# A change to a kernel

A Trainium2 kernel in raw Bass. Each change is traced through the code before it is run; then its result is given, and at the end why.

## The inputs

From the reference program:

~~~python
kernel_name = 'mk_adaln_d2_jaxref_r4_ce3a7d'
~~~

The reference program's inputs, by name, type and shape:

~~~text
L0_attn_x: float32 [8, 1024, 256]
L0_attn_Wq: float32 [256, 256]
L0_attn_bq: float32 [256]
L0_attn_Wk: float32 [256, 256]
L0_attn_bk: float32 [256]
L0_attn_Wv: float32 [256, 256]
L0_attn_bv: float32 [256]
L0_attn_Wo: float32 [256, 256]
L0_attn_bo: float32 [256]
L0_attn_Wpk: float32 [256, 256]
L0_attn_bpk: float32 [256]
L0_attn_Wpq: float32 [256, 256]
L0_attn_bpq: float32 [256]
L0_attn_rel_emb: float32 [256, 256]
L0_ffn_w_gate: float32 [704, 256]
L0_ffn_w_up: float32 [704, 256]
L0_ffn_w_down: float32 [256, 704]
L0_c: float32 [8, 256]
L0_wmod: float32 [256, 1536]
L1_attn_in_proj_w: float32 [2, 1024, 256]
L1_attn_conv_w: float32 [2, 512, 4]
L1_attn_conv_b: float32 [2, 512]
L1_attn_x_proj_w: float32 [2, 48, 512]
L1_attn_dt_proj_w: float32 [2, 512, 16]
L1_attn_dt_proj_b: float32 [2, 512]
L1_attn_A_log: float32 [2, 512, 16]
L1_attn_Dskip: float32 [2, 512]
L1_attn_out_proj_w: float32 [2, 256, 512]
L1_attn_ln_w: float32 [2, 256]
L1_attn_ln_b: float32 [2, 256]
L1_ffn_w_gate: float32 [704, 256]
L1_ffn_w_up: float32 [704, 256]
L1_ffn_w_down: float32 [256, 704]
L1_c: float32 [8, 256]
L1_wmod: float32 [256, 1536]
~~~

## The kernel

This version passes the check below. Parts that the changes do not touch are left out, as marked.

~~~python
import math
import concourse.bass as bass
from concourse import mybir
from contextlib import ExitStack
FP32 = mybir.dt.float32
BF16 = mybir.dt.bfloat16
U32 = mybir.dt.uint32
ALU = mybir.AluOpType
ACT = mybir.ActivationFunctionType
AX = mybir.AxisListType
P = 128
D = 256
# ... lines 13 to 17 left out
IC = INNER // P
STATE = 16
# ... lines 20 to 25 left out
EPS = 1e-5
# ... lines 27 to 29 left out
BANK = 512
def ge(eng, sem, value):
    if not (isinstance(value, int) and value <= 0):
        eng.wait_ge(sem, value)
# ... lines 34 to 39 left out
    def plus(self, k):
        return Tile(self.j + (self.u + k) // 2, (self.u + k) % 2)
class Steps:
    def __init__(self, eng, sem, base=0):
        self.eng, self.sem, self.base, self.n = eng, sem, base, 0
    def issued(self, ins):
        ins.then_inc(self.sem, 1)
        self.n += 1
    def wait(self):
        self.eng.wait_ge(self.sem, self.base + self.n)
    def __call__(self, ins):
        self.issued(ins)
        self.wait()
# ... lines 53 to 56 left out
    for step, src, out, tmp, amax, scale, inv, rows, width in jobs:
        step.issued(v.tensor_reduce(amax, blocks(src), axis=AX.X, op=ALU.max, apply_absolute_value=True))
    for step, src, out, tmp, amax, scale, inv, rows, width in jobs:
        step.wait()
        step.issued(v.tensor_scalar(scale, amax, 1.0 / 6.0, 1e-12, ALU.mult, ALU.max))
    for step, src, out, tmp, amax, scale, inv, rows, width in jobs:
        step.wait()
        step.issued(v.tensor_scalar(amax, scale, 1.0 + 2.0 ** -22, None, ALU.mult))
    for step, src, out, tmp, amax, scale, inv, rows, width in jobs:
        step.wait()
        step.issued(v.reciprocal(inv, amax))
    for step, src, out, tmp, amax, scale, inv, rows, width in jobs:
# ... lines 69 to 71 left out
    for step, src, out, tmp, amax, scale, inv, rows, width in jobs:
        step.wait()
        step.issued(v.tensor_scalar(tmp.bitcast(U32), out.bitcast(U32), 0x7F800000, None, ALU.bitwise_and))
    for step, src, out, tmp, amax, scale, inv, rows, width in jobs:
        step.wait()
        step.issued(v.tensor_scalar(tmp, tmp, 1.0, 1.5 * 2.0 ** 22, ALU.max, ALU.mult))
    for step, src, out, tmp, amax, scale, inv, rows, width in jobs:
        step.wait()
        step.issued(v.tensor_tensor(out, out, tmp, ALU.add))
    for step, src, out, tmp, amax, scale, inv, rows, width in jobs:
# ... lines 82 to 111 left out
        scale = ctx.enter_context(nc.sbuf_tensor(f"{name}_scale", [P, wide // BLOCK], FP32))
# ... lines 113 to 116 left out
        ready = ctx.enter_context(nc.semaphore(f"{name}_ready"))
# ... lines 118 to 171 left out
        def sb(n, shape, dt=FP32):
            return ctx.enter_context(nc.sbuf_tensor(f"{name}_{n}", shape, dt))
        def sem(n):
            sems.append(ctx.enter_context(nc.semaphore(f"{name}_{n}")))
            return sems[-1]
# ... lines 177 to 264 left out
def position_tables(nc, relT, relT_back, w_pk, w_pq, b_pk, b_pq, scale, split_dram,
                    key_ext, query_ext, key_edge, query_edge, head_mask, table_dram):
    sems = []
    with ExitStack() as ctx:
        def sb(n, shape, dt=FP32):
            return ctx.enter_context(nc.sbuf_tensor(f"pos_{n}", shape, dt))
        def sem(n):
            sems.append(ctx.enter_context(nc.semaphore(f"pos_{n}")))
            return sems[-1]
        rel = sb("rel", [P, 2, DC, EXT])
        w = sb("w", [P, 2, DC, D])
        bias = sb("bias", [P, 2, DC])
# ... lines 277 to 342 left out
        def _(dve):
            step = Steps(dve, s_chain)
            ge(dve, s_mask, 3)
            for k, edge, ends in ((0, key_edge, (0, EXT - 2)), (1, query_edge, (EXT - 2, 0))):
                for f in range(DC):
# ... lines 348 to 351 left out
                    for j, (to, width, first) in enumerate(DIFFERENCES[k]):
                        at = ends[j if k == 0 else 1 - j]
# ... lines 354 to 360 left out
def attention_stage(nc, x, columns, wqT, wkT, wvT, bq, bk, bv, scale, ident, key_edge, query_edge,
# ... lines 362 to 367 left out
    with ExitStack() as ctx:
        def sb(n, shape, dt=FP32):
            return ctx.enter_context(nc.sbuf_tensor(f"st_{n}", shape, dt))
        def pb(n, shape, dt=FP32):
            return ctx.enter_context(nc.psum_tensor(f"st_{n}", shape, dt))
        def sem(n):
            sems.append(ctx.enter_context(nc.semaphore(f"st_{n}")))
            return sems[-1]
        w = sb("w", [P, 3, DC, D])
        bias = sb("bias", [P, 2, DC])
# ... lines 378 to 381 left out
        mv = sb("mv", [P, TT, 2])
        spare = sb("spare", [P, 1])
        rstd = sb("rstd", [P, 2, TT])
        half = sb("half", [P, TT])
# ... lines 386 to 477 left out
        def _(dve):
            ge(dve, s_w, 16 * 6)
            ge(dve, s_vpad, 2)
            def batch(b):
# ... lines 482 to 502 left out
                for side in range(2):
                    for f in range(DC):
                        for g in range(NH):
                            k = (side * DC + f) * NH + g
                            cols = slice(g * BANK, (g + 1) * BANK)
# ... lines 508 to 512 left out
                    for g in range(NH):
                        cols = slice(g * BANK, (g + 1) * BANK)
# ... lines 515 to 570 left out
        def _(act):
# ... lines 572 to 574 left out
            def batch(b):
# ... lines 576 to 585 left out
                for side in range(2):
                    for f in range(DC):
                        for g in range(NH):
                            k = (side * DC + f) * NH + g
                            ge(act, s_qk, b * NPROJ + k + 1)
                            nc.scalar.activation(full[:, side, f, g * BANK:(g + 1) * BANK], qk_ps[:, k % 2, :],
                                                 ACT.Identity, bias=bias[:, side, f:f + 1],
                                                 scale=1.0 if side else scale).then_inc(s_full, 1)
# ... lines 594 to 601 left out
def attention_loop(nc, ident, key_ext, query_ext, q_st, kl_st, kr_st, v_st, table_dram, ctx_dram, heads, T):
# ... lines 603 to 615 left out
    with ExitStack() as ctx:
        def sb(n, shape, dt=FP32):
            return ctx.enter_context(nc.sbuf_tensor(f"at_{n}", shape, dt))
        def pb(n, shape, dt=FP32):
            return ctx.enter_context(nc.psum_tensor(f"at_{n}", shape, dt))
        def sem(n):
            sems.append(ctx.enter_context(nc.semaphore(f"at_{n}")))
            return sems[-1]
# ... lines 624 to 727 left out
        def _(pe):
# ... lines 729 to 796 left out
            def sum_lanes(group, h):
                done = h.n * GROUPS + group
# ... lines 799 to 830 left out
        def _(act):
# ... lines 832 to 836 left out
            def exps(m1, i):
                ge(act, s_max, m1 + 1)
                ge(act, s_T, m1 * 2 - 2)
                nc.scalar.activation(probs[:, i % 2, :], s_ps[:, i % 2, :], ACT.Exp, bias=nmax[:, i % 2:i % 2 + 1],
                                     scale=1.0).then_inc(s_exp, 1)
# ... lines 842 to 845 left out
            def keep_context(group, n):
                done = n * GROUPS + group
# ... lines 848 to 872 left out
        def _(dve):
# ... lines 874 to 889 left out
            def normalise(group, n0, u0, more=1):
                done = n0 * GROUPS + group
# ... lines 892 to 920 left out
def attention_output(nc, x_in, x_out, mods, ctx_dram, woT, bo, ident, batches):
# ... lines 922 to 924 left out
    with ExitStack() as ctx:
        def sb(n, shape, dt=FP32):
            return ctx.enter_context(nc.sbuf_tensor(f"ao_{n}", shape, dt))
        def sem(n):
            sems.append(ctx.enter_context(nc.semaphore(f"ao_{n}")))
            return sems[-1]
# ... lines 931 to 942 left out
        s_o, s_b, s_g, s_y, s_st = sem("product"), sem("biased"), sem("gated"), sem("y"), sem("stored")
# ... lines 944 to 1026 left out
def attention_phase(nc, x_in, x_out, mods, columns, a, ident, batches):
# ... lines 1028 to 1030 left out
    scale = 1.0 / math.sqrt(DK * 3)
# ... lines 1032 to 1038 left out
    with ExitStack() as ctx:
        def sb(n, shape, dt=FP32):
            return ctx.enter_context(nc.sbuf_tensor(f"att_{n}", shape, dt))
# ... lines 1042 to 1052 left out
def ffn_phase(nc, name, x_in, x_out, mods, w_gate, w_up, w_down, ident, batches):
# ... lines 1054 to 1058 left out
    with ExitStack() as ctx:
        def sb(n, shape, dt=FP32):
            return ctx.enter_context(nc.sbuf_tensor(f"{name}_{n}", shape, dt))
        def pb(n, shape, dt=FP32):
            return ctx.enter_context(nc.psum_tensor(f"{name}_{n}", shape, dt))
        def sem(n):
            sems.append(ctx.enter_context(nc.semaphore(f"{name}_{n}")))
            return sems[-1]
# ... lines 1067 to 1083 left out
        rstd = sb("rstd", [P, 2])
        half, eps = sb("half", [P, 1]), sb("eps", [P, 1])
        spare = sb("spare", [P, 1])
        shift = sb("shift", [P, 1])
# ... lines 1088 to 1110 left out
        s_xchain, s_hchain, s_xq, s_xT, s_xqT = sem("xchain"), sem("hchain"), sem("xq_done"), sem("xT_done"), sem("xqT_done")
# ... lines 1112 to 1118 left out
        QSTEPS, AT_MASK = 7, 5
# ... lines 1120 to 1133 left out
        def mod_row(tile, kind):
            return mod[:, bass.ds(tile.j // pairs_per_batch, 1), kind, :].rearrange("p a d -> p (a d)")
# ... lines 1136 to 1226 left out
        def _(dve):
# ... lines 1228 to 1231 left out
            def body(t, early, ahead, norm, turn, middle, hturn, last):
# ... lines 1233 to 1240 left out
                if middle:
                    k, u = t.n, t.u
                    hd = hq[:, u, :]
                    hstep = Steps(dve, s_hchain, k * QSTEPS)
# ... lines 1245 to 1353 left out
        def _(act):
            act.wait_ge(s_magic, 1)
            def body(t, early, ahead, norm, turn, middle, hturn, last):
# ... lines 1357 to 1362 left out
                if ahead:
# ... lines 1364 to 1367 left out
                    nc.scalar.activation(xn[:, u, :], x[:, u, :], ACT.Identity, bias=shift[:, :],
                                         scale=rstd[:, 1:2]).then_inc(s_centered, 1)
                if norm:
                    act.wait_ge(s_xchain, t.plus(2).n * QSTEPS + AT_MASK)
                    nc.scalar.activation(xtmp[:, :], xtmp[:, :], ACT.Identity, bias=magic[:, :],
                                         scale=MAGIC_STEP).then_inc(s_xstep, 1)
                if hturn:
# ... lines 1375 to 1381 left out
                    nc.scalar.activation(hqT[0:cw, u, FC - 1, :], hT_ps[0:cw, whole:whole + P],
                                         ACT.Copy).then_inc(s_hqT, 1)
                if middle:
                    act.wait_ge(s_hchain, t.n * QSTEPS + AT_MASK)
                    nc.scalar.activation(htmp[:, :], htmp[:, :], ACT.Identity, bias=magic[:, :],
                                         scale=MAGIC_STEP).then_inc(s_hstep, 1)
# ... lines 1388 to 1395 left out
SLOTS = IC * STATE
# ... lines 1397 to 1401 left out
AT_DTK_DVE, AT_DTK_POOL = (59, 9, 22, 39), (63, 13, 26, 43)
AT_Z, AT_Z_ACT = (40, 43, 54, 56), (46, 49, 60, 62)
# ... lines 1404 to 1417 stand in the diff
TC_DVE, TC_POOL = slots_before(IC * STATE, False), slots_before(IC * STATE, True)
EXP_LN = "natural_log_exp_and_others"
class Item(Tile):
# ... lines 1421 to 1423 left out
    def plus(self, k):
        t = super().plus(k)
# ... lines 1426 to 1432 stand in the diff
        a_exp = ctx.enter_context(nc.sbuf_tensor(f"{name}_a_exp", [P, IC, STATE], FP32))
        for n in ("loaded", "exp_done", "weights_made"):
            sems.append(ctx.enter_context(nc.semaphore(f"{name}_{n}")))
        loaded, exp_done, made = sems
        ctx.callback(clear_semaphores, nc, sems)
        block = ctx.enter_context(nc.Block())
        @block.sync
        def _(sp):
            inT = w["inT"][layer].rearrange("(c p) n -> p c n", p=P)
            sp.dma_start(wx[:, :, :], inT[:, :, 0:INNER]).then_inc(loaded, 16)
            sp.dma_start(wz[:, :, :], inT[:, :, INNER:2 * INNER]).then_inc(loaded, 16)
            sp.dma_start(taps[:, :, :], w["conv_w"][layer].rearrange("(c p) k -> p c k", p=P)).then_inc(loaded, 16)
            sp.dma_start(xpT[:, :, :], w["xpT"][layer].rearrange("(c p) n -> p c n", p=P)).then_inc(loaded, 16)
            sp.dma_start(dtT[:, :], w["dtT"][layer]).then_inc(loaded, 16)
            sp.dma_start(outT[:, :, :], w["outT"][layer].rearrange("(c p) n -> p c n", p=P)).then_inc(loaded, 16)
            sp.dma_start(cols[:, :, :], w["cols"][layer]).then_inc(loaded, 16)
            sp.dma_start(a_exp[:, :, :], w["A_log"][layer].rearrange("(c p) n -> p c n", p=P)).then_inc(loaded, 16)
            sp.wait_ge(loaded, 16 * 8)
        @block.scalar
        def _(act):
            act.wait_ge(loaded, 16 * 8)
            nc.scalar.activation(a_exp[:, :, :], a_exp[:, :, :], ACT.Exp).then_inc(exp_done, 1)
        @block.vector
        def _(dve):
            dve.wait_ge(loaded, 16 * 8)
# ... lines 1458 to 1463 stand in the diff
def mamba_layer(nc, name, layer, x_src, x_base, x_dst, mods, w, ident, batches):
    T = x_src.shape[0] // batches
    assert T == 2 * BANK
    items = 2 * batches
    QT = BANK // P
    first, last = layer == 0, layer == LAYERS - 1
    bc_dram = nc.dram_tensor(f"{name}_bc_rows", (2, 2 * STATE, BANK), FP32, kind="Internal").ap()
    with ExitStack() as ctx:
        def sb(n, shape, dt=FP32):
            return ctx.enter_context(nc.sbuf_tensor(f"{name}_{n}", shape, dt))
        def pb(n, shape, dt=FP32):
            return ctx.enter_context(nc.psum_tensor(f"{name}_{n}", shape, dt))
        sems = []
        def sem(n):
            sems.append(ctx.enter_context(nc.semaphore(f"{name}_{n}")))
# ... lines 1479 to 1491 stand in the diff
        src = sb("src", [P, QT, D])
        xin = sb("xin", [P, 2, QT, D])
        stats = sb("stats", [P, 2, QT, 6])
# ... lines 1495 to 1502 stand in the diff
        edge = sb("edge", [P, IC, TAPS - 1])
        u = sb("u", [P, 2, IC, BANK])
        sz = sb("sz", [P, 2, IC, BANK])
        xd = sb("xd", [RANK + 2 * STATE, BANK])
# ... lines 1507 to 1512 stand in the diff
        bc = sb("bc", [P, 2, STATE, BANK])
        bx = sb("bx", [P, RINGS, BANK])
        g = sb("g", [P, RINGS, BANK])
        carry = sb("carry", [P, SLOTS])
        yz = sb("yz", [P, IC, BANK])
        o_sb = sb("o_sb", [P, QT, D])
        hs_sb = sb("hs_sb", [P, 2, BANK])
        dA = pb("dA", [P, DA_RING, BANK])
        hs = pb("hs", [P, 2, BANK])
        y_ps = pb("y_ps", [P, 2, BANK])
# ... lines 1523 to 1543 stand in the diff
                ("out", 1, -1), ("dt", 2, 0), ("out", 2, -1), ("out", 3, -1), ("xc", 2, 1), ("conv", 1, 1), ("xc", 3, 1),
                ("conv", 2, 1), ("dt", 3, 0), ("conv", 3, 1), ("z", 0, 1), ("z", 1, 1), ("xd", 0, 1), ("dt", 0, 1),
                ("z", 2, 1), ("z", 3, 1)]
        PER = {"dt": (s_dpc, IC), "out": (s_oc, QT), "z": (s_zc, IC), "T": (s_Tc, 2), "xc": (s_xcc, IC), "conv": (s_cvc, IC),
               "xd": (s_xdc, 1)}
        def ring_bank(kind, i, k, rel):
            at = RING.index((kind, i, rel))
            return (at + len(RING) * k.u) % 2
        def ring_free(pe, kind, i, k, rel, head, scan, tail):
            here = {1: head, 0: scan, -1: tail}
            at = RING.index((kind, i, rel)) - 2
# ... lines 1555 to 1570 left out
        def state(s1):
            if s1 in TIMES_C_POOL:
                return hs_sb[:, slots_before(s1, True) % 2, :]
            return hs[:, slots_before(s1, False) % 2, :]
# ... lines 1575 to 1590 left out
        def _(sp):
# ... lines 1592 to 1603 left out
            def body(k, ahead, head, scan, tail):
                if tail:
                    t = k.plus(-1)
                    if last:
                        ge(sp, s_res, t.n)
                        sp.dma_start(mod[:, :, :], mods[bass.ds(t.j, 1), 2:3, :].to_broadcast([P, 1, D])).then_inc(s_xres, 16)
                        sp.dma_start(xin[:, 0, :, :], item_rows(x_src, t)).then_inc(s_xres, 16)
                        sp.dma_start(xin[:, 1, :, :], item_rows(x_base, t)).then_inc(s_xres, 16)
                if tail:
                    t = k.plus(-1)
                    sp.wait_ge(s_res, t.n + 1)
                    sp.dma_start(item_rows(x_dst, t), o_sb[:, :, :]).then_inc(s_st, 16)
                if ahead:
                    load_rows(k.plus(2))
                if head:
                    t = k.plus(1)
                    sp.wait_ge(s_xdc, t.n + 1)
                    sp.dma_start(bc_dram[t.u], xd[RANK:RANK + 2 * STATE, :]).then_inc(s_bcs, 16)
                    sp.wait_ge(s_bcs, t.n * 16 + 16)
                    for q in range(4):
                        n = q * 4
                        if not first_body(k):
                            sp.wait_ge(s_bx, k.n * SLOTS + (IC - 1) * STATE + n + 4)
                            sp.wait_ge(s_y, k.n * SLOTS + (IC - 1) * STATE + n + 4)
                        for i in range(2):
                            rows_of = bc_dram[t.u, i * STATE + n:i * STATE + n + 4, :].rearrange("n t -> (n t)")
                            sp.dma_start(bc[:, i, n:n + 4, :], rows_of.unsqueeze(0).to_broadcast([P, 4 * BANK])
# ... lines 1631 to 1634 left out
            if first:
                sp.wait_ge(s_mod, 16 * (batches + 1))
        @block.gpsimd
        def _(pool):
# ... lines 1639 to 1645 stand in the diff
                    if scan:
                        if n == 0:
# ... lines 1648 to 1650 left out
                        ge(pool, s_scan, k.n * SLOTS + s - RINGS + 1)
                        pool.tensor_tensor(bx[:, s % RINGS, :], dtu[:, c, :], bc[:, 0, n, :], ALU.mult).then_inc(s_bx, 1)
                    if s >= POOL_LAG and scan or s < POOL_LAG and tail:
                        t, s1 = (k, s - POOL_LAG) if s >= POOL_LAG else (k.plus(-1), SLOTS + s - POOL_LAG)
                        if s1 in TIMES_C_POOL:
                            m1 = t.n * SLOTS + s1
                            pool.wait_ge(s_scan, m1 + 1)
# ... lines 1658 to 1681 stand in the diff
                            pool.wait_ge(s_xin, t.n + 1)
# ... lines 1683 to 1693 stand in the diff
        @block.vector
        def _(dve):
            dve.wait_ge(s_const, 16 * 2)
            def times_c(k, s):
# ... lines 1698 to 1737 stand in the diff
                    c, n = divmod(s, STATE)
                    m = k.n * SLOTS + s
                    if scan:
                        dve.wait_ge(s_dA, m + 1)
                        if s in TIMES_C_POOL:
                            ge(dve, s_gp, k.n * TC_POOL + slots_before(s, True) - 1)
# ... lines 1744 to 1749 stand in the diff
                    if s > 0 and scan or s == 0 and tail:
                        if s > 0 and c == 0 and (n - 1) % 4 == 0:
                            dve.wait_ge(s_bc[(n - 1) // 4], k.n * 32 + 32)
                        times_c(k, s)
# ... lines 1754 to 1810 stand in the diff
            def body(k, ahead, head, scan, tail):
                b, a = k.plus(-1), k.plus(1)
                flags = (head, scan, tail)
                def in_proj(i):
# ... lines 1815 to 1817 left out
                    for f in range(DC):
                        mm = nc.tensor.matmul(ring[:, ring_bank("xc", i, k, 1), :], wx[:, f, i * P:(i + 1) * P],
# ... lines 1820 to 1834 left out
                for s in range(SLOTS):
# ... lines 1836 to 1853 left out
                    if head and s in AT_T:
                        i = AT_T.index(s)
                        if i == 0:
                            pe.wait_ge(s_rows, (a.n + 1) if first else (a.n * 16 + 16))
# ... lines 1858 to 1869 left out
                    if head and s == AT_XDBL:
                        pe.wait_ge(s_u, a.n + 1)
                        ring_free(pe, "xd", 0, k, 1, *flags)
                        for c in range(IC):
                            mm = nc.tensor.matmul(ring[0:RANK + 2 * STATE, ring_bank("xd", 0, k, 1), :], xpT[:, c, :],
# ... lines 1875 to 1877 left out
                        dt_proj(a, 0, 1)
                    if s > 0 and scan or s == 0 and tail:
# ... lines 1880 to 1897 stand in the diff
                    m = t.n * IC + c
                    act.wait_ge(s_dp, m + 1)
                    ge(act, s_dt, m)
                    src_ps = ring[:, ring_bank("dt", c, k, rel), :]
                    nc.scalar.activation(v[:, :], src_ps, ACT.Identity, bias=cols[:, 1, c:c + 1])
                    nc.scalar.activation(e[:, :], src_ps, ACT.Abs, bias=cols[:, 1, c:c + 1]).then_inc(s_dpc, 1)
                    act.wait_ge(s_dpc, m + 1)
# ... lines 1905 to 1911 stand in the diff
                        if n == 0:
                            act.wait_ge(s_dt, k.n * IC + c + 1)
# ... lines 1914 to 1919 stand in the diff
                        act.wait_ge(s_zc, k.n * IC + IC)
                        nc.scalar.activation(sz[:, k.u, :, :], sz[:, k.u, :, :], ACT.Silu).then_inc(s_sz, 1)
                        nc.scalar.preload_act_table_set(EXP_LN)
                    if tail and s in AT_OUT_ACT:
                        i = AT_OUT_ACT.index(s)
                        act.wait_ge(s_o, b.n * QT + i + 1)
                        if i == 0:
                            ge(act, s_st, b.n * 16)
                        nc.scalar.activation(o_sb[:, i, :], ring[:, ring_bank("out", i, k, -1), 0:D],
                                             ACT.Copy).then_inc(s_oc, 1)
                    if head and s in AT_Z_ACT:
# ... lines 1931 to 1934 left out
                        nc.scalar.activation(sz[:, a.u, i, :], ring[:, ring_bank("z", i, k, 1), :], ACT.Copy).then_inc(s_zc, 1)
                    if head and first and s == AT_XIN:
                        ge(act, s_res, k.n)
                        act.wait_ge(s_hrow, a.n + 1)
                        nc.scalar.activation(xin[:, a.u, :, :], src[:, :, :], ACT.Copy).then_inc(s_xin, 1)
                    if head and s in AT_T_ACT:
# ... lines 1941 to 1945 left out
                        nc.scalar.activation(xT[:, :, o:o + rows * P],
                                             ring[:, ring_bank("T", i, k, 1), :].rearrange("p (f q) -> p f q", f=DC),
                                             ACT.Copy).then_inc(s_Tc, 1)
                    if head and s in AT_XC_ACT:
                        i = AT_XC_ACT.index(s)
# ... lines 1951 to 1953 left out
                        nc.scalar.activation(xc[:, i % 2, 0:TAPS - 1], edge[:, i, :] if a.u else zeros[:, :], ACT.Copy)
                        if not a.u:
                            nc.scalar.activation(edge[:, i, :], bank[:, BANK - TAPS + 1:BANK], ACT.Copy)
                        nc.scalar.activation(xc[:, i % 2, TAPS - 1:], bank, ACT.Copy).then_inc(s_xcc, 1)
                    if head and s in AT_CONV_ACT:
# ... lines 1959 to 1965 stand in the diff
                    if head and s == AT_U:
                        act.wait_ge(s_cvc, a.n * IC + IC)
                        nc.scalar.activation(u[:, a.u, :, :], u[:, a.u, :, :], ACT.Silu).then_inc(s_u, 1)
                        nc.scalar.preload_act_table_set(EXP_LN)
                    if head and s == AT_XDBL_ACT:
                        act.wait_ge(s_xd, a.n + 1)
                        ge(act, s_dp, k.n * IC + IC)
                        ge(act, s_bcs, a.n * 16)
                        nc.scalar.activation(xd[:, :], ring[0:RANK + 2 * STATE, ring_bank("xd", 0, k, 1), :],
# ... lines 1975 to 1980 stand in the diff
    def dram(n, shape):
        return nc.dram_tensor(n, shape, FP32, kind="Internal").ap()
    mods = [dram(f"mods{i}", (batches, 2, 3, D)) for i in range(2)]
    x1, x2, x_mid, x3 = (dram(n, (tokens, D)) for n in ("x1", "x2", "x_mid", "x3"))
    with ExitStack() as ctx:
        ident = ctx.enter_context(nc.sbuf_tensor("ident", [P, P], FP32))
        make_identity(nc, ident)
        with nc.sbuf_tensor("columns", [P, 2, DC, batches], FP32) as columns:
            modulation_phase(nc, "m0", a["c0"], a["wmod0"], ident, mods[0], columns)
            attention_phase(nc, a["x"], x1, mods[0][:, 0], columns, a, ident, batches)
# ... lines 1991 to 2017 left out
    for n, src in (("inT", "in_proj_w"), ("xpT", "x_proj_w"), ("dtT", "dt_proj_w"),
                   ("outT", "out_proj_w")):
# ... lines 2020 to 2029 left out
~~~

## The check

Each version is built for the chip and then run in the instruction-level simulator with its race detector on. The run must end, and the outputs must be finite and agree with the reference within bounds. A version can fail by a data race, a semaphore race, a deadlock, NaN or inf, wrong values, a read of memory that it has not written, or a refusal by the build. The simulator fills memory that was never written with NaN and refuses most reads of bytes that still belong to an earlier tile. The race detector takes semaphore waits and drains, with what follows from them, as order. Queue order serves between TensorE's matmuls and transposes, except in the row-tile case below; on another engine it does not order a compute instruction's write after an earlier compute instruction's read, whatever the distance. It also counts as data races, when nothing orders them, two engines on one PSUM bank and 32-partition quadrant, reads included; two matmuls from different row tiles of one tiling mode into one bank and quadrant; and two Pool instructions in which different Q7 cores both read or both write the same 16 partitions, the cores being counted from each operand's start partition. A wait on an engine's compute instruction covers its earlier compute instructions. Most reads of SBUF or PSUM bytes last written under another tensor's name are refused, padding included.

## Change 1, to the kernel above

~~~diff
--- before.py
+++ after.py
@@ -1404,14 +1404,16 @@
 AT_U = 45
 AT_SILU_Z = 12
 AT_XDBL, AT_XDBL_ACT = 47, 53
-AT_Y, AT_Y_POOL = (29, 38, 54, 4), (34, 43, 59, 9)
-AT_ONORM = 32
+AT_Y = (29, 38, 54, 4)
+AT_ONORM = 26
 AT_RES = 44
+AT_OCENTER, AT_OSCALE = 34, 37
+AT_HCENTER, AT_HSCALE = 56, 59
 AT_XIN = 48
 AT_LN = 50
 RINGS = 4
 DA_RING = 2
-TIMES_C_POOL = tuple(s for s in range(IC * STATE) if s * 22 // (IC * STATE) != (s + 1) * 22 // (IC * STATE))
+TIMES_C_POOL = tuple(s for s in range(IC * STATE) if s * 17 // (IC * STATE) != (s + 1) * 17 // (IC * STATE))
 POOL_LAG = 3
 def slots_before(s, pool):
     return sum((i in TIMES_C_POOL) == pool for i in range(s))
@@ -1426,7 +1428,7 @@
         return Item(t.j, t.u, None if self.n_static is None else self.n_static + k)
 def first_body(k):
     return k.n_static == -1
-def mamba_weights(nc, name, w, layer, ident, wx, diag, wz, xpT, dtT, outT, cols, a_neg):
+def mamba_weights(nc, name, w, layer, ident, wx, diag, skip, wz, xpT, dtT, outT, cols, a_neg):
     sems = []
     with ExitStack() as ctx:
         taps = ctx.enter_context(nc.sbuf_tensor(f"{name}_taps", [P, IC, TAPS], FP32))
@@ -1458,6 +1460,7 @@
             for c in range(IC):
                 for k in range(TAPS):
                     nc.vector.tensor_scalar(diag[:, c, k, :], ident[:, :], taps[:, c, k:k + 1], None, ALU.mult)
+                nc.vector.tensor_scalar(skip[:, c, :], ident[:, :], cols[:, 2, c:c + 1], None, ALU.mult)
             dve.wait_ge(exp_done, 1)
             nc.vector.tensor_scalar(a_neg[:, :, :], a_exp[:, :, :], -1.0, None, ALU.mult).then_inc(made, 1)
             dve.wait_ge(made, 1)
@@ -1479,13 +1482,14 @@
             return sems[-1]
         wx = sb("wx", [P, DC, INNER])
         diag = sb("diag", [P, IC, TAPS, P])
+        skip = sb("skip", [P, IC, P])
         wz = sb("wz", [P, DC, INNER])
         xpT = sb("xpT", [P, IC, RANK + 2 * STATE])
         dtT = sb("dtT", [RANK, INNER])
         outT = sb("outT", [P, IC, D])
         cols = sb("cols", [P, 3, IC])
         a_neg = sb("a_neg", [P, IC, STATE])
-        mamba_weights(nc, f"{name}_w", w, layer, ident, wx, diag, wz, xpT, dtT, outT, cols, a_neg)
+        mamba_weights(nc, f"{name}_w", w, layer, ident, wx, diag, skip, wz, xpT, dtT, outT, cols, a_neg)
         nrow = 2 if first else 1
         mod = sb("mod", [P, nrow, D])
         ln = sb("ln", [P, 2, D])
@@ -1495,8 +1499,11 @@
         mv = sb("mv", [P, 2, QT, 2])
         rstd = sb("rstd", [P, 2, 2, QT])
         half = sb("half", [P, QT])
+        eps = sb("eps", [P, QT])
+        minus = sb("minus", [P, QT])
+        shift = sb("shift", [P, 2, QT])
         spare = sb("spare", [P, 1])
-        one = sb("one", [P, 1])
+        one, minus_one = sb("one", [P, 1]), sb("minus_one", [P, 1])
         zeros = sb("zeros", [P, TAPS - 1])
         xT = sb("xT", [P, DC, BANK])
         xc = sb("xc", [P, 2, BANK + TAPS - 1])
@@ -1507,6 +1514,7 @@
         v = sb("v", [P, BANK])
         e = sb("e", [P, BANK])
         p1 = sb("p1", [P, BANK])
+        q1 = sb("q1", [P, BANK])
         lnp = sb("lnp", [P, BANK])
         dt = sb("dt", [P, IC, BANK])
         dtu = sb("dtu", [P, IC, BANK])
@@ -1523,21 +1531,23 @@
         ring = pb("ring", [P, 2, BANK])
         s_const, s_set, s_mod = sem("const_loaded"), sem("const_set"), sem("mod_loaded")
         s_src, s_xres = sem("src_loaded"), sem("xres_loaded")
-        s_hchain, s_hve, s_hrs, s_hrow, s_xin = (sem(n) for n in ("hchain", "h_vareps", "h_rstd", "h_rows", "xin_kept"))
+        s_hchain, s_hrs, s_hrow, s_xin = (sem(n) for n in ("hchain", "h_rstd", "h_rows", "xin_kept"))
         s_T, s_Tc, s_xc, s_xcc = sem("x_turned"), sem("x_turned_kept"), sem("xc"), sem("xc_kept")
         s_cv, s_cvc, s_u = sem("conv"), sem("conv_kept"), sem("u_done")
         s_xd, s_xdc, s_bcs = sem("xdbl"), sem("xdbl_kept"), sem("bc_stored")
         s_bc = [sem(f"bc_loaded{q}") for q in range(4)]
         s_dp, s_dpc, s_achain, s_ln, s_vchain, s_dt, s_dtu = (sem(n) for n in (
-            "dtproj", "dtproj_read", "act_chain", "log_done", "dve_chain", "dt_done", "dtu_done"))
+            "dtproj", "dtproj_read", "act_chain", "log_done", "log_added", "dt_done", "dtu_done"))
+        s_norm = [sem("h_norm"), sem("o_norm")]
+        s_hcen, s_ocen = sem("h_centered"), sem("o_centered")
         s_dA, s_bx, s_scan, s_g, s_y = (sem(n) for n in ("dA", "bx", "scan", "g", "y"))
         s_gp = sem("g_pool")
         s_z, s_zc, s_sz = sem("z"), sem("z_kept"), sem("sz_done")
-        s_yc, s_yz = sem("y_combined"), sem("y_gated")
-        s_o, s_oc, s_ochain, s_ove, s_ors = (sem(n) for n in ("out", "out_kept", "ochain", "o_vareps", "o_rstd"))
+        s_yz, s_rest, s_carry = sem("y_gated"), sem("rest_done"), sem("carry_kept")
+        s_o, s_oc, s_ochain, s_ors = (sem(n) for n in ("out", "out_kept", "ochain", "o_rstd"))
         s_res, s_st = sem("res"), sem("stored")
-        HSTEPS = 4
-        OSTEPS = 5 if not last else 7
+        HSTEPS = 3
+        OSTEPS = 4 if not last else 6
         s_rows = s_hrow if first else s_src
         rows = QT // 2
         RING = [("T", 0, 1), ("T", 1, 1), ("dt", 1, 0), ("xc", 0, 1), ("xc", 1, 1), ("conv", 0, 1), ("out", 0, -1),
@@ -1639,7 +1649,18 @@
             pool.memset(half[:, :], -0.5).then_inc(s_set, 1)
             pool.memset(one[:, :], 1.0).then_inc(s_set, 1)
             pool.memset(zeros[:, :], 0.0).then_inc(s_set, 1)
-            pool.wait_ge(s_set, 3)
+            pool.memset(eps[:, :], EPS).then_inc(s_set, 1)
+            pool.memset(minus[:, :], -1.0).then_inc(s_set, 1)
+            pool.memset(minus_one[:, :], -1.0).then_inc(s_set, 1)
+            pool.wait_ge(s_set, 6)
+            def norm_scale(t, side, done):
+                at = t.n * 2
+                pool.tensor_tensor(rstd[:, side, 0, :], mv[:, side, :, 1], eps[:, :], ALU.add).then_inc(s_norm[side], 1)
+                pool.tensor_tensor(shift[:, side, :], mv[:, side, :, 0], minus[:, :], ALU.mult)
+                pool.wait_ge(s_norm[side], at + 1)
+                pool.tensor_tensor(rstd[:, side, 1, :], rstd[:, side, 0, :], half[:, :], ALU.pow).then_inc(s_norm[side], 1)
+                pool.wait_ge(s_norm[side], at + 2)
+                pool.tensor_tensor(shift[:, side, :], shift[:, side, :], rstd[:, side, 1, :], ALU.mult).then_inc(done, 1)
             def body(k, ahead, head, scan, tail):
                 for s in range(SLOTS):
                     c, n = divmod(s, STATE)
@@ -1658,24 +1679,22 @@
                             ge(pool, s_y, m1 - RINGS + 1)
                             pool.tensor_tensor(g[:, s1 % RINGS, :], state(s1), bc[:, 1, s1 % STATE, :],
                                                ALU.mult).then_inc(s_gp, 1)
-                    def gate_y(t, c):
-                        pool.wait_ge(s_sz, t.n + 1)
-                        pool.wait_ge(s_yc, t.n * IC + c + 1)
-                        pool.tensor_tensor(yz[:, c, :], yz[:, c, :], sz[:, t.u, c, :], ALU.mult).then_inc(s_yz, 1)
                     def make_dtu(t, c):
                         ge(pool, s_dA, (t.n - 1) * SLOTS + (c + 1) * STATE)
-                        pool.wait_ge(s_vchain, (t.n * IC + c + 1) * 2)
+                        pool.wait_ge(s_ln, t.n * IC + c + 1)
+                        pool.tensor_tensor(e[:, :], q1[:, :], e[:, :], ALU.subtract).then_inc(s_rest, 1)
+                        pool.wait_ge(s_rest, t.n * IC + c + 1)
+                        pool.wait_ge(s_vchain, t.n * IC + c + 1)
                         pool.tensor_tensor(dt[:, c, :], v[:, :], e[:, :], ALU.subtract).then_inc(s_dt, 1)
                         ge(pool, s_bx, (t.n - 1) * SLOTS + (c + 1) * STATE)
                         pool.wait_ge(s_dt, t.n * IC + c + 1)
                         pool.tensor_tensor(dtu[:, c, :], dt[:, c, :], u[:, t.u, c, :], ALU.mult).then_inc(s_dtu, 1)
-                    if tail and s == AT_Y_POOL[3]:
-                        gate_y(k.plus(-1), IC - 1)
                     if scan and s in AT_DTK_POOL[1:]:
                         make_dtu(k, AT_DTK_POOL.index(s))
-                    if tail and s == AT_ONORM + 5:
-                        pool.wait_ge(s_ove, k.plus(-1).n + 1)
-                        pool.tensor_tensor(rstd[:, 1, 1, :], rstd[:, 1, 0, :], half[:, :], ALU.pow).then_inc(s_ors, 1)
+                    if tail and s == AT_ONORM + 3:
+                        t = k.plus(-1)
+                        pool.wait_ge(s_ochain, t.n * OSTEPS + 2)
+                        norm_scale(t, 1, s_ors)
                     if tail and s == AT_RES:
                         t = k.plus(-1)
                         if first:
@@ -1683,11 +1702,10 @@
                         pool.wait_ge(s_ochain, (t.n + 1) * OSTEPS)
                         pool.tensor_tensor(o_sb[:, :, :], o_sb[:, :, :], xin[:, t.u if first else 1, :, :],
                                            ALU.add).then_inc(s_res, 1)
-                    if ahead and first and s == AT_LN + 5:
-                        pool.wait_ge(s_hve, k.plus(2).n + 1)
-                        pool.tensor_tensor(rstd[:, 0, 1, :], rstd[:, 0, 0, :], half[:, :], ALU.pow).then_inc(s_hrs, 1)
-                    if scan and s in AT_Y_POOL[:3]:
-                        gate_y(k, AT_Y_POOL.index(s))
+                    if ahead and first and s == AT_LN + 3:
+                        t = k.plus(2)
+                        pool.wait_ge(s_hchain, t.n * HSTEPS + 2)
+                        norm_scale(t, 0, s_hrs)
                     if head and s == AT_DTK_POOL[0]:
                         make_dtu(k.plus(1), 0)
             run(pool, body)
@@ -1698,40 +1716,29 @@
                 t, s1 = (k, s - 1) if s > 0 else (k.plus(-1), SLOTS - 1)
                 c, n = divmod(s1, STATE)
                 m = t.n * SLOTS + s1
-                dve.wait_ge(s_scan, m + 1)
-                if t.u == 0:
-                    nc.vector.tensor_copy(carry[:, s1:s1 + 1], state(s1)[:, BANK - 1:BANK])
                 if s1 not in TIMES_C_POOL:
+                    dve.wait_ge(s_scan, m + 1)
                     ge(dve, s_y, m - RINGS + 1)
                     nc.vector.tensor_tensor(g[:, s1 % RINGS, :], state(s1), bc[:, 1, n, :], ALU.mult).then_inc(s_g, 1)
             def combine(t, c):
+                dve.wait_ge(s_sz, t.n + 1)
                 dve.wait_ge(s_y, t.n * SLOTS + (c + 1) * STATE)
                 ge(dve, s_o, t.n * QT)
-                nc.vector.scalar_tensor_tensor(yz[:, c, :], u[:, t.u, c, :], cols[:, 2, c:c + 1], y_ps[:, c % 2, :],
-                                               ALU.mult, ALU.add).then_inc(s_yc, 1)
-            def norm_stats(step, x, side):
+                nc.vector.tensor_tensor(yz[:, c, :], y_ps[:, c % 2, :], sz[:, t.u, c, :], ALU.mult).then_inc(s_yz, 1)
+            def norm_stats(x, side):
                 for i in range(QT):
                     ins = nc.vector.bn_stats(stats[:, side, i, :], x[:, i, :])
-                step(ins)
-            def norm_aggr(step, side, ready):
+                return ins
+            def norm_aggr(side):
                 nc.vector.memset(spare[:, :], 0.0)
                 for i in range(QT):
                     ins = nc.vector.bn_aggr(mv[:, side, i, :], stats[:, side, i, :])
-                step(ins)
-                nc.vector.tensor_scalar(rstd[:, side, 0, :], mv[:, side, :, 1], EPS, None, ALU.add).then_inc(ready, 1)
-            def center(x, out, side):
-                for i in range(QT):
-                    ins = nc.vector.tensor_scalar(out[:, i, :], x[:, i, :], mv[:, side, i, 0:1],
-                                                  rstd[:, side, 1, i:i + 1], ALU.subtract, ALU.mult)
                 return ins
             def mod_row(i):
                 return mod[:, i:i + 1, :].to_broadcast([P, QT, D])
-            def softplus(t, c):
-                m = t.n * IC + c
-                dve.wait_ge(s_ln, m + 1)
-                step = Steps(dve, s_vchain, m * 2)
-                step(nc.vector.scalar_tensor_tensor(e[:, :], p1[:, :], 1.0, e[:, :], ALU.subtract, ALU.subtract))
-                step(nc.vector.scalar_tensor_tensor(v[:, :], v[:, :], 0.0, lnp[:, :], ALU.max, ALU.add))
+            def softplus_sum(t, c):
+                dve.wait_ge(s_ln, t.n * IC + c + 1)
+                nc.vector.scalar_tensor_tensor(v[:, :], v[:, :], 0.0, lnp[:, :], ALU.max, ALU.add).then_inc(s_vchain, 1)
             def body(k, ahead, head, scan, tail):
                 b, a, a2 = k.plus(-1), k.plus(1), k.plus(2)
                 for s in range(SLOTS):
@@ -1744,6 +1751,8 @@
                         else:
                             ge(dve, s_g, k.n * TC_DVE + slots_before(s, False) - 1)
                         dve.wait_ge(s_bx, m + 1)
+                        if k.u == 0:
+                            ge(dve, s_carry, k.j * SLOTS + s - 1)
                         nc.vector.tensor_tensor_scan(state(s), dA[:, s % DA_RING, :], bx[:, s % RINGS, :],
                                                      initial=carry[:, s:s + 1] if k.u else 0.0,
                                                      op0=ALU.mult, op1=ALU.add).then_inc(s_scan, 1)
@@ -1754,57 +1763,50 @@
                     if tail and s == AT_Y[3]:
                         combine(b, IC - 1)
                     if scan and s in AT_DTK_DVE[1:]:
-                        softplus(k, AT_DTK_DVE.index(s))
+                        softplus_sum(k, AT_DTK_DVE.index(s))
                     if scan and s in AT_Y[:3]:
                         combine(k, AT_Y.index(s))
                     if tail:
-                        ostep = Steps(dve, s_ochain, b.n * OSTEPS)
+                        done = b.n * OSTEPS
                         if s == AT_ONORM:
                             dve.wait_ge(s_oc, b.n * QT + QT)
-                            norm_stats(ostep, o_sb, 1)
+                            norm_stats(o_sb, 1).then_inc(s_ochain, 1)
                         if s == AT_ONORM + 1:
-                            ostep.n = 1
-                            norm_aggr(ostep, 1, s_ove)
-                        if s == AT_ONORM + 3:
-                            ostep.n = 2
-                            dve.wait_ge(s_ors, b.n + 1)
-                            ostep(center(o_sb, o_sb, 1))
-                        if s == AT_ONORM + 4:
-                            ostep.n = 3
-                            ostep(nc.vector.tensor_tensor(o_sb[:, :, :], o_sb[:, :, :],
-                                                          ln[:, 0:1, :].to_broadcast([P, QT, D]), ALU.mult))
-                        if s == AT_ONORM + 5:
-                            ostep.n = 4
-                            ostep(nc.vector.tensor_tensor(o_sb[:, :, :], o_sb[:, :, :],
-                                                          ln[:, 1:2, :].to_broadcast([P, QT, D]), ALU.add))
-                        if s == AT_ONORM + 6:
-                            ostep.n = 5
-                            if last:
-                                dve.wait_ge(s_xres, b.n * 48 + 48)
-                                ostep(nc.vector.tensor_tensor(o_sb[:, :, :], o_sb[:, :, :], xin[:, 0, :, :], ALU.add))
-                        if last and s == AT_ONORM + 7:
-                            ostep.n = 6
-                            ostep(nc.vector.tensor_tensor(o_sb[:, :, :], o_sb[:, :, :], mod_row(0), ALU.mult))
+                            dve.wait_ge(s_ochain, done + 1)
+                            norm_aggr(1).then_inc(s_ochain, 1)
+                        if s == AT_OSCALE:
+                            dve.wait_ge(s_ocen, b.n + 1)
+                            nc.vector.tensor_tensor(o_sb[:, :, :], o_sb[:, :, :],
+                                                    ln[:, 0:1, :].to_broadcast([P, QT, D]), ALU.mult).then_inc(s_ochain, 1)
+                        if s == AT_OSCALE + 1:
+                            dve.wait_ge(s_ochain, done + 3)
+                            nc.vector.tensor_tensor(o_sb[:, :, :], o_sb[:, :, :],
+                                                    ln[:, 1:2, :].to_broadcast([P, QT, D]), ALU.add).then_inc(s_ochain, 1)
+                        if last and s == AT_OSCALE + 2:
+                            dve.wait_ge(s_ochain, done + 4)
+                            dve.wait_ge(s_xres, b.n * 48 + 48)
+                            nc.vector.tensor_tensor(o_sb[:, :, :], o_sb[:, :, :], xin[:, 0, :, :],
+                                                    ALU.add).then_inc(s_ochain, 1)
+                        if last and s == AT_OSCALE + 3:
+                            dve.wait_ge(s_ochain, done + 5)
+                            nc.vector.tensor_tensor(o_sb[:, :, :], o_sb[:, :, :], mod_row(0), ALU.mult).then_inc(s_ochain, 1)
                     if ahead and first:
-                        hstep = Steps(dve, s_hchain, a2.n * HSTEPS)
+                        done = a2.n * HSTEPS
                         if s == AT_LN:
                             dve.wait_ge(s_src, a2.n * 16 + 16)
-                            norm_stats(hstep, src, 0)
+                            norm_stats(src, 0).then_inc(s_hchain, 1)
                         if s == AT_LN + 1:
-                            hstep.n = 1
-                            norm_aggr(hstep, 0, s_hve)
-                        if s == AT_LN + 3:
-                            hstep.n = 2
-                            dve.wait_ge(s_hrs, a2.n + 1)
-                            hstep(center(src, src, 0))
-                        if s == AT_LN + 4:
-                            hstep.n = 3
+                            dve.wait_ge(s_hchain, done + 1)
+                            norm_aggr(0).then_inc(s_hchain, 1)
+                        if s == AT_HSCALE:
+                            dve.wait_ge(s_hcen, a2.n + 1)
                             dve.wait_ge(s_mod, a2.j * 16 + 16)
-                            hstep(nc.vector.tensor_tensor(src[:, :, :], src[:, :, :], mod_row(0), ALU.mult))
-                        if s == AT_LN + 5:
+                            nc.vector.tensor_tensor(src[:, :, :], src[:, :, :], mod_row(0), ALU.mult).then_inc(s_hchain, 1)
+                        if s == AT_HSCALE + 2:
+                            dve.wait_ge(s_hchain, done + 3)
                             nc.vector.tensor_tensor(src[:, :, :], src[:, :, :], mod_row(1), ALU.add).then_inc(s_hrow, 1)
                     if head and s == AT_DTK_DVE[0]:
-                        softplus(a, 0)
+                        softplus_sum(a, 0)
             run(dve, body)
         @block.tensor
         def _(pe):
@@ -1880,18 +1882,19 @@
                         t, s1 = (k, s - 1) if s > 0 else (b, SLOTS - 1)
                         c, n = divmod(s1, STATE)
                         if n == 0:
-                            ge(pe, s_yc, t.n * IC + c - 1)
+                            ge(pe, s_yz, t.n * IC + c - 1)
+                            nc.tensor.matmul(y_ps[:, c % 2, :], skip[:, c, :], u[:, t.u, c, :], start=True, stop=False)
                         if s1 in TIMES_C_POOL:
                             pe.wait_ge(s_gp, t.n * TC_POOL + slots_before(s1 + 1, True))
                         else:
                             pe.wait_ge(s_g, t.n * TC_DVE + slots_before(s1 + 1, False))
                         nc.tensor.matmul(y_ps[:, c % 2, :], ident[:, :], g[:, s1 % RINGS, :],
-                                         start=(n == 0), stop=(n == STATE - 1)).then_inc(s_y, 1)
+                                         start=False, stop=(n == STATE - 1)).then_inc(s_y, 1)
             run(pe, body)
         @block.scalar
         def _(act):
             nc.scalar.preload_act_table_set(EXP_LN)
-            act.wait_ge(s_set, 3)
+            act.wait_ge(s_set, 6)
             def body(k, ahead, head, scan, tail):
                 b, a = k.plus(-1), k.plus(1)
                 def log_steps(t, c, rel):
@@ -1905,7 +1908,15 @@
                     step = Steps(act, s_achain, m * 2)
                     step(nc.scalar.activation(e[:, :], e[:, :], ACT.Exp, scale=-1.0))
                     step(nc.scalar.activation(p1[:, :], e[:, :], ACT.Identity, bias=one[:, :]))
+                    nc.scalar.activation(q1[:, :], p1[:, :], ACT.Identity, bias=minus_one[:, :])
                     nc.scalar.activation(lnp[:, :], p1[:, :], ACT.Ln).then_inc(s_ln, 1)
+                def keep_carry(t, s1):
+                    nc.scalar.activation(carry[:, s1:s1 + 1], state(s1)[:, BANK - 1:BANK], ACT.Copy).then_inc(s_carry, 1)
+                def center(x, side):
+                    for i in range(QT):
+                        ins = nc.scalar.activation(x[:, i, :], x[:, i, :], ACT.Identity, bias=shift[:, side, i:i + 1],
+                                                   scale=rstd[:, side, 1, i:i + 1])
+                    return ins
                 for s in range(SLOTS):
                     c, n = divmod(s, STATE)
                     if scan:
@@ -1914,6 +1925,11 @@
                         ge(act, s_scan, k.n * SLOTS + s - DA_RING + 1)
                         nc.scalar.activation(dA[:, s % DA_RING, :], dt[:, c, :], ACT.Exp,
                                              scale=a_neg[:, c, n:n + 1]).then_inc(s_dA, 1)
+                        if k.u == 0 and s >= DA_RING:
+                            keep_carry(k, s - DA_RING)
+                    if tail and b.u == 0 and s < DA_RING:
+                        act.wait_ge(s_scan, b.n * SLOTS + SLOTS - DA_RING + s + 1)
+                        keep_carry(b, SLOTS - DA_RING + s)
                     if scan and s in AT_DTK_ACT[1:]:
                         log_steps(k, AT_DTK_ACT.index(s), 0)
                     if scan and s == AT_SILU_Z:
@@ -1959,7 +1975,7 @@
                         i = AT_CONV_ACT.index(s)
                         act.wait_ge(s_cv, a.n * IC + i + 1)
                         if i == 0:
-                            ge(act, s_yc, (a.n - 1) * IC)
+                            ge(act, s_yz, (a.n - 1) * IC)
                             ge(act, s_dtu, (a.n - 1) * IC)
                         nc.scalar.activation(u[:, a.u, i, :], ring[:, ring_bank("conv", i, k, 1), :], ACT.Identity,
                                              bias=cols[:, 0, i:i + 1]).then_inc(s_cvc, 1)
@@ -1975,6 +1991,13 @@
                                              ACT.Copy).then_inc(s_xdc, 1)
                     if head and s == AT_DTK_ACT[0]:
                         log_steps(a, 0, 1)
+                    if tail and s == AT_OCENTER:
+                        act.wait_ge(s_ors, b.n + 1)
+                        center(o_sb, 1).then_inc(s_ocen, 1)
+                    if ahead and first and s == AT_HCENTER:
+                        t = k.plus(2)
+                        act.wait_ge(s_hrs, t.n + 1)
+                        center(src, 0).then_inc(s_hcen, 1)
             run(act, body)
 def network(nc, a, y, batches):
     tokens = a["x"].shape[0]
~~~

### Trace

**Step 1, the diff by hunk.**
- Constants: `AT_Y_POOL` goes, `AT_ONORM` 32→26, centre and scale slots are added, `TIMES_C_POOL` 22→17 of 64.
- `mamba_weights`: new `skip` = ident × `cols[:, 2, c]`.
- Buffers: `skip` (2 KiB per partition), `eps`, `minus`, `shift`, `minus_one`, `q1` (2 KiB).
- Semaphores: `s_norm`, `s_hcen`, `s_ocen`, `s_rest`, `s_carry` arrive. `s_hve`, `s_ove`, `s_yc` go. `HSTEPS` becomes 3 and `OSTEPS` 4 or 6.
- Pool: six memsets, `norm_scale`, and the `e` subtraction in `make_dtu`. `gate_y` goes.
- DVE: the carry copy goes, `combine` also gates, centring goes, and the scan gains an `s_carry` wait for `k.u == 0`.
- PE: a `skip` matmul opens each `y_ps` group, and the ident matmuls take `start=False`.
- ACT: `q1`, `keep_carry`, `center`, and waits moved to `s_yz`.

**Step 2, skip weights.** Each `skip` write precedes the DVE's `a_neg` op, whose `made` wait covers earlier DVE instructions. `cols` is covered by `loaded` at 128. The first PE read follows `mamba_weights`. Closed for both ordering and ownership.

**Step 3, the y_ps group.** At n == 0 the skip matmul has `start=True`, then 16 ident matmuls accumulate. The output is 512 fp32, exactly one bank, and c%2 alternates banks. The Trainium skill's PSUM page says `first_mm` clears the bits of the bank, and no other group sits in this one. Reuse waits on `ge(pe, s_yz, t.n*IC + c - 1)`: at c=2, item 0, the value is 1, so combine(0) has read bank 0. `combine` takes one PSUM and one SBUF input, which is legal. `s_y` is incremented after the skip matmul and so covers it. Overwriting `u` waits for `s_yz` at (a.n-1)*4, which follows all skip reads of that earlier item.

**Step 4, softplus.** Pool waits `s_ln`, which comes after `q1` on the ACT queue, so `q1` is complete. `e = q1 - e` has both inputs written. Pool then waits for `s_rest` and `s_vchain` at m+1 and writes `dt = v - e`. Before, DVE formed (p1-1)-e; the value is the same up to rounding. The guard on rewriting `v`, `e` for the next item is in the visible `ge(act, s_dt, m)`, which covers both Pool reads. `q1` is also covered by it.

**Step 5, norm.** Pool `norm_scale` starts after `s_ochain` done+2, meaning aggr is complete. `s_norm` +1 covers only the rstd add, but `shift = mv*-1` is an earlier instruction than the pow that bears +2, so the final multiply sees it. ACT centres after `s_ors`; DVE scales after `s_ocen`. For the next item, step counts 2 + (2 or 4) equal `OSTEPS`; for h, 2 + 1 equal `HSTEPS`. Each count agrees.

**Step 6, carry waits and deadlock.** ACT step s: dA(s) waits for s-1 scans in item 0, then `keep_carry(k, s-2)`. DVE scan(s) waits for `s_carry` ≥ s-1, i.e. carries 0..s-2. At s=2: dA(2) needs scan(0), carry(0) follows, scan(2) needs carry count 1. No cycle. At s=63 the count is 62, supplied at ACT step 63. The last two carries come in the next body, and the wait at k.j=1, s=0 is 63. No deadlock appears from these counts.

**Step 7, does the carry read share a PSUM bank with DVE?** Slot 0 is not in `TIMES_C_POOL`: members satisfy s+1 = ceil(64j/17), giving 3, 7, 11, 15, 18, …, 60, 63. So `state(0)` is `hs[:, 0, :]`, a 2 KiB PSUM bank. DVE order in item 0 is scan(0), scan(1), then `times_c(k, 1)`, which reads `state(0)` for g(0), then scan(2). ACT, after dA(2), issues `keep_carry(k, 0)`, which reads `state(0)[:, BANK-1:BANK]` on all four quadrants.
What orders g(0) against that read?
- ACT's only relevant wait is `ge(act, s_scan, … s - DA_RING + 1)` = 1, met by scan(0), before g(0) is issued.
- DVE before g(0) waits for `s_scan` ≥ 1 and `ge(dve, s_y, -3)`, which is vacuous.
- scan(1) before it waits for carry ≥ 0, vacuous, and dA(1), which ACT issues before carry(0).

Neither side waits on the other. Two engines read one bank and quadrant with no order, which the check counts as a race. The PSUM page likewise reports ScalarE-read with VectorE-read raising `PSUM_COLLISION`. Formerly both reads were on DVE, so this conflict is new.

**Step 8, the item wrap.** The DVE share is 47, odd. slots_before(62, False) = 62-16 = 46, so slot 62 is in hs bank 0, and slot 0 of the next item is again bank 0. The scan guard at k.n=1 is `s_g` ≥ 46, which omits g(62), the 47th. At that wrap scan(0) overwrites the bank g(62) read on the same engine, and queue order does not serve there. Can `s_bx` close it? Pool's printed wait is on scans only; lines 1648 to 1650 are left out. The visible bc quarter-0 load needs `s_y` only up to slot 51. Independently, with k.u=1 the scan has no `s_carry` wait: it waits for dA(0), which ACT issues before `keep_carry(b, 62)`. ACT's read of `state(62)` and DVE's write of the same bank are therefore unordered too. Pool's 17 is odd as well: slots 63 and 3 share `hs_sb` half 0, but the later slot leaves some room.

**Step 9, carry as initial.** For k.u=1, `carry[:, s]` is read after the dA(s) wait. carry(0..61) were issued earlier on ACT, so they are covered; carry(62) and carry(63) precede dA(62) likewise. This one closes.

**Step 10, weighing.** Space growth is about 4 KiB and operands look legal. The earliest fault is step 7's unordered ACT and DVE reads of hs bank 0 at the first scanned item; step 8's overwrite of an unread carry comes one item later. Neither depends on a rare schedule for a detector that works from waits. The forecast is a data race in PSUM.

Verdict before the run: it fails with a data race (chance of passing: 4 in 100).

### Result

The version failed with a data race.

~~~text
PsumBankConflict: PSUM bank conflict (core 0): DVE READ(mb0_hs) and the earlier Activation READ(mb0_hs) both use PSUM bank 2, partitions 0-31, and nothing orders them: the earlier instruction is Activation instruction #4684 and engine DVE is only synchronized with Activation instructions through #4682.
Prior Instruction I-14870 : ACT Activation out=[dt.float32@mb0_carry_set:[[64, 128], [1, 1]]] in=[dt.float32@mb0_hs_set+511:[[1024, 128], [1, 1]], 0, 1, 0] func=ActivationFunctionType.Copy  update:S[mb0_carry_kept]++1
Current Instruction I-9401 : DVE TensorTensor wait:S[mb0_scan]>=1 out=[dt.float32@mb0_g_set:[[2048, 128], [1, 512]]] in=[dt.float32@mb0_hs_set:[[1024, 128], [1, 512]], dt.float32@mb0_bc_set+8192:[[16384, 128], [1, 512]]] op=AluOpType.mult  update:S[mb0_g]++1
~~~

## Trying a fix

Step 7: ACT #4684 is `keep_carry(k, 0)`; DVE's `s_scan` >= 1 multiply is g(0), synchronized only through #4682; bank 2 is `hs[:, 0, :]`. The carry must wait for its multiply. Step 8's wrap also needs g(62) and carry(62) before `scan(0)`; `bx(3)` already covers Pool's wrap.

~~~diff
--- before.py
+++ after.py
@@ -1750,8 +1750,10 @@
                             ge(dve, s_gp, k.n * TC_POOL + slots_before(s, True) - 1)
                         else:
-                            ge(dve, s_g, k.n * TC_DVE + slots_before(s, False) - 1)
+                            ge(dve, s_g, k.n * TC_DVE + max(slots_before(s, False) - 1, 0))
                         dve.wait_ge(s_bx, m + 1)
                         if k.u == 0:
                             ge(dve, s_carry, k.j * SLOTS + s - 1)
+                        elif s == 0:
+                            dve.wait_ge(s_carry, k.j * SLOTS + SLOTS - 1)
                         nc.vector.tensor_tensor_scan(state(s), dA[:, s % DA_RING, :], bx[:, s % RINGS, :],
                                                      initial=carry[:, s:s + 1] if k.u else 0.0,
@@ -1912,4 +1914,6 @@
                     nc.scalar.activation(lnp[:, :], p1[:, :], ACT.Ln).then_inc(s_ln, 1)
                 def keep_carry(t, s1):
+                    if s1 not in TIMES_C_POOL:
+                        act.wait_ge(s_g, t.n * TC_DVE + slots_before(s1 + 1, False))
                     nc.scalar.activation(carry[:, s1:s1 + 1], state(s1)[:, BANK - 1:BANK], ACT.Copy).then_inc(s_carry, 1)
                 def center(x, side):
~~~

ACT at step s now waits for g(s-2), which DVE issues at step s-1 without needing carry(s-2), and `scan(s)` already waits for that carry. At the wrap, counts 47 and 63 cover g(62) and carry(62), and dA(0) precedes that carry, so no cycle appears there. The risk is a deadlock through left-out ACT slots, since ACT may now run one step less ahead, or a second fault in the untested norm and gating code. A pass is likely. Chance of passing: 83 in 100.

The patched version passed the check.

The run confirms that holding the carry until g(s1) has read the bank closes the reported conflict, with no deadlock or later fault in the check; nothing ran on a chip. The patch cures the fault and keeps the carry copies on ACT, giving up some run-ahead of ACT. The two wrap waits were not tested alone. At `k.u == 1` the g(62) one adds nothing, since carry(62) now waits for g(62) and `scan(0)` waits for carry(62). At a wrap to `k.u == 0`, whether it was needed rests partly on left-out Pool lines.

## Why change 1 failed

The deciding rule is in the check's statement and on the Trainium skill's PSUM page: two engines may not touch one bank and quadrant unordered, reads included. Before the change both reads were on DVE. A chip is exposed too where the two reads overlap in time: the page measured ScalarE-read against VectorE-read raising `PSUM_COLLISION` on 20/20 executes of overlapping streams, mostly with wrong data. This kernel on a chip: not run.

The trace in hindsight. Step 7 decided it and named the very pair that the message fits.

The first result settles step 7 only; step 8's wrap faults were not reached. On the printed lines the ACT one stands at `k.u == 1`, since carry(62) comes after dA(0) and `scan(0)` had no carry wait there. It and the DVE one both rest partly on the left-out Pool lines ahead of bx(0), for which `scan(0)` waits. The patched version orders both with waits and leaves the parity odd. Before the change the shares were 42 and 22, both even, so the reuse wait also held at the wrap. Step 8's "leaves some room" for Pool names a distance, which is not an order; `s_bx` gives the order: Pool issues its product for slot 63 at its step 2, before bx(3), which scan(3) waits for.

To carry over. When a read of a PSUM tile moves to another engine, check it against the reads that stay as well as the writes, by bank and quadrant. When the number of slots sharing a two-bank ring changes, recount the parity at the item wrap against the reuse wait.
